# A change to a kernel

A Trainium2 kernel in raw Bass. Each change is traced through the code before it is run; then its result is given, and at the end why.

## The inputs

The reference program's inputs, by name, type and shape:

~~~text
x: float32 [4, 512, 256]
ctx_1024: float32 [4, 64, 256]
mask_Bx1xS2_ik0: int32 [4, 1, 64]
g_xattn: float32 [1]
g_ffn: float32 [1]
L0_xattn_WQ: float32 [256, 256]
L0_xattn_bQ: float32 [256]
L0_xattn_WK: float32 [256, 256]
L0_xattn_bK: float32 [256]
L0_xattn_WV: float32 [256, 256]
L0_xattn_bV: float32 [256]
L0_xattn_WO: float32 [256, 256]
L0_xattn_bO: float32 [256]
L0_ffn_w_gate: float32 [256, 8]
L0_ffn_b_gate: float32 [8]
L0_ffn_W1: float32 [8, 256, 1024]
L0_ffn_b1: float32 [8, 1024]
L0_ffn_W2: float32 [8, 1024, 256]
L0_ffn_b2: float32 [8, 256]
~~~

## The kernel

This version passes the check below. Parts that the changes do not touch are left out, as marked.

~~~python
from contextlib import ExitStack
import numpy as np
import concourse.bass as bass
from concourse import mybir
F32 = mybir.dt.float32
F16 = mybir.dt.float16
BF16 = mybir.dt.bfloat16
I32 = mybir.dt.int32
ALU = mybir.AluOpType
ACT = mybir.ActivationFunctionType
AX = mybir.AxisListType
P = 128
B, S, D = 4, 512, 256
KEYS = 64
HEADS, DK = 16, 16
DC = D // P
N = B * S
TILES = N // P
TPB = S // P
PAIRS = HEADS // 2
PVW = 2 * DK + 2
E, F = 8, 1024
FC = F // P
HALF = F // 2
SLOTS = TILES + E - 1
NONE = N
EPS = 1e-5
POOL_CUTS = 4
PSC = 4096.0
WSC = 16.0
CHUNKS = 2 * E
PLACE = 4 * F
MAGIC = 12582912.0
QUAD = 32
BCH = (F + D) // 2
BROWS = 2 * QUAD + E
C_ID = 0
C_BLK = C_ID + P
C_EM8 = C_BLK + P // DK
C_K128 = C_EM8 + E
C_VAL = C_K128 + TILES
C_ECOL = C_VAL + TILES
C_SLOT = C_ECOL + 1
C_END = C_SLOT + SLOTS
H_UP = 0
H_ONE = H_UP + P
H_IOTA = H_ONE + P
H_END = H_IOTA + P
def flamingo_block(nc, x, ctx, mask_row, mask_col, gates, wq, wk, wv, wo, bias_cols, bias_rows,
                   w_gate, b_gate, w1, w2, b12, c32, c16, out):
    x1_dram = nc.dram_tensor("x1_rows", (N, D), F32, kind="Internal").ap()
    with ExitStack() as stack:
        def sb(name, shape, dt=F32):
            return stack.enter_context(nc.sbuf_tensor(name, shape, dt))
        def sem(name):
            return stack.enter_context(nc.semaphore(name))
        weights = sb("weights", [P, (CHUNKS + 1) * PLACE], F16)
        w_parts = weights[:, :].rearrange("p (t n f) -> p t n f", n=4, f=F)
        w_raw = weights[:, :].bitcast(F32).rearrange("p (t n f) -> p t n f", n=2, f=F)
        stage = sb("stage", [P, TILES * D + B * DC * HALF])
        x_sb = stage[:, 0:TILES * D].rearrange("p (t d) -> p t d", d=D)
        k_blk = stage[:, TILES * D:].rearrange("p (b c n) -> p b c n", b=B, c=DC)
        residual = stage[:, 0:SLOTS * D].rearrange("p (a d) -> p a d", d=D)
# ... lines 64 to 74 left out
        bq4 = sb("bq4", [P, DC])
        bo_g = sb("bo_g", [P, D])
        mcol_i = sb("mcol_i", [P, B], I32)
        mcol = sb("mcol", [P, B])
# ... lines 79 to 88 left out
        wv_sb = work_c[:, 2 * D:4 * D].rearrange("p (c d) -> p c d", c=DC)
        rows = w_raw[:, CHUNKS, 0, :]
        k_t = rows[:, 0:2 * D].rearrange("p (c b k) -> p c b k", c=DC, b=B)
        k_m = rows[:, 2 * D:4 * D].rearrange("p (c b k) -> p c b k", c=DC, b=B)
# ... lines 93 to 96 left out
        inv_keys = sb("inv_keys", [P, B])
        early = w_raw[:, CHUNKS, 1, :]
        v_tmp = early[:, :].rearrange("p (b d) -> p b d", b=B)
        x_stats = early[:, 0:TILES * 6].rearrange("p (t n) -> p t n", n=6)
# ... lines 101 to 133 left out
        slot_is = sb("slot_is", [BROWS, SLOTS])
        slot_at = sb("slot_at", [P, SLOTS], I32)
        pos = sb("pos", [P, TILES])
        slot_a = sb("slot_a", [P, TILES])
# ... lines 138 to 153 left out
        ps = stack.enter_context(nc.psum_tensor("ps", [P, 8 * 512], F32))
        def bank(n, count=1):
            return ps[:, 512 * n:512 * (n + count)]
# ... lines 157 to 162 left out
        LOGIT = PAIRS * PVW
# ... lines 164 to 174 left out
        w1_scaled = sem("w1_scaled")
        w1_hi_made = sem("w1_hi_made")
        w1_lo_made = sem("w1_lo_made")
        w2_hi_made = sem("w2_hi_made")
        w2_lo_made = sem("w2_lo_made")
        b12_zeroed = sem("b12_zeroed")
        b12_loaded = sem("b12_loaded")
        b12_step = sem("b12_step")
# ... lines 183 to 189 left out
        kv_ready = sem("kv_ready")
        keys_mixed = sem("keys_mixed")
        keys_spread = sem("keys_spread")
        tanh_ready = sem("tanh_ready")
        bq4_ready = sem("bq4_ready")
        bo_ready = sem("bo_ready")
        var_ready = sem("var_ready")
        std_ready = sem("std_ready")
        xn_ready = sem("xn_ready")
        xb_ready = sem("xb_ready")
        turned_x = sem("turned_x")
        copied_x = sem("copied_x")
# ... lines 202 to 255 left out
        def tile(t):
            return not isinstance(t, int) or 0 <= t < TILES
        def pipeline1(eng, step):
            for i in range(-2, FULL1[0]):
                step(i)
            with eng.Fori(*FULL1) as i:
                step(i)
            for i in range(FULL1[1], TILES + 2):
                step(i)
        FULL3 = (1, 1 + (SLOTS - 4) // 2 * 2)
        def slot(a):
            return not isinstance(a, int) or 0 <= a < SLOTS
        def pipeline3(eng, step):
            for a in range(-3, FULL3[0]):
                step(a, a % 2)
            with eng.Fori(*FULL3, 2) as a:
                for n in range(2):
                    step(a + n, (FULL3[0] + n) % 2)
            for a in range(FULL3[1], SLOTS):
                step(a, a % 2)
        def wait_past(eng, s, value):
            if not isinstance(value, int) or value > 0:
                eng.wait_ge(s, value)
        def spread_keys(eng, b):
            for c in range(DC):
                ins = eng.tensor_tensor(
                    k_blk[:, b, c, :].rearrange("p (h k) -> p h k", k=KEYS),
                    k_m[:, c, b, :].unsqueeze(1).to_broadcast([P, P // DK, KEYS]),
                    c32_sb[:, C_BLK:C_BLK + P // DK].unsqueeze(2).to_broadcast([P, P // DK, KEYS]),
                    ALU.mult)
            return ins
        @block.sync
        def _(sp):
            for n in range(B):
                sp.dma_start(x_sb[:, n * TPB:(n + 1) * TPB, :],
                             x[n * S:(n + 1) * S, :].rearrange("(t p) d -> p t d", p=P)
                             ).then_inc(x_loaded[n], 16)
            def load_weights(t):
                sp.dma_start(w_raw[:, t + 1, 0, :], w1[bass.ds(t * P, P), :]).then_inc(w1_loaded, 16)
                sp.dma_start(w_raw[:, t + 1, 1, :].rearrange("p (f d) -> p f d", d=D),
                             w2[bass.ds(t * HALF, HALF), :].rearrange("(f p) d -> p f d", p=P)
                             ).then_inc(w2_loaded, 16)
            def last_weights_loaded(t):
                sp.wait_ge(w1_loaded, 16 * t)
                sp.wait_ge(w2_loaded, 16 * t)
            def store_rows(t):
                sp.wait_ge(x1_made, t + 1)
                sp.dma_start(x1_dram[bass.ds(t * P, P), :], x1_now[:, :]).then_inc(x1_stored, 16)
            sp.wait_ge(kv_loaded, 48)
            sp.wait_ge(small_loaded, 144)
            sp.wait_ge(wqo_loaded, 32)
            load_weights(0)
            last_weights_loaded(1)
            load_weights(1)
            sp.wait_ge(kv_ready, 1)
            sp.wait_ge(keys_spread, B - 1)
            with sp.Fori(0, TILES - 2) as t:
                last_weights_loaded(t + 2)
                load_weights(t + 2)
                store_rows(t)
            store_rows(TILES - 2)
            store_rows(TILES - 1)
            sp.wait_ge(x1_stored, 16 * TILES)
        @block.gpsimd
        def _(pool):
            pool.wait_ge(keys_mixed, DC)
            for b in range(1, B):
                spread_keys(pool, b).then_inc(keys_spread, 1)
            pool.wait_ge(bo_ready, 1)
            with pool.Fori(0, TILES) as t:
                pool.wait_ge(xn_ready, t + 1)
                pool.tensor_tensor(x_sb[:, t, :], x_sb[:, t, :], bo_g[:, :], ALU.add
                                   ).then_inc(xb_ready, 1)
                pool.wait_ge(w1_hi_made, t + 1)
                for q in range(POOL_CUTS):
                    cols = slice(q * F // POOL_CUTS, (q + 1) * F // POOL_CUTS)
                    ins = pool.tensor_tensor(w_parts[:, t, 1, cols], w_raw[:, t + 1, 0, cols],
                                             w_parts[:, t, 0, cols], ALU.subtract)
                ins.then_inc(w1_lo_made, 1)
            pool.memset(b12_f[:, :], 0.0).then_inc(b12_zeroed, 1)
            pool.wait_ge(b12_zeroed, 1)
            for n in range(2):
                cols = slice(n * BCH, (n + 1) * BCH)
                wait_past(pool, b12_step, 6 * n)
                for q in range(3):
                    pool.dma_start(b12_f[q * QUAD:q * QUAD + E, :], b12[:, cols]).then_inc(b12_loaded, 16)
                pool.wait_ge(b12_loaded, 48 * (n + 1))
                if (n + 1) * BCH == F + D:
                    pool.tensor_scalar(b12_f[:, F - n * BCH:], b12_f[:, F - n * BCH:], WSC, None, ALU.mult
                                       ).then_inc(b2_scaled, 1)
                    pool.wait_ge(b2_scaled, 1)
                pool.tensor_copy(b12_rows[:, cols], b12_f[:, :]).then_inc(b12_step, 1)
                pool.wait_ge(b12_step, 6 * n + 1)
                pool.tensor_tensor(b12_f[:, :], b12_f[:, :], b12_rows[:, cols], ALU.subtract
                                   ).then_inc(b12_step, 1)
                pool.wait_ge(b12_step, 6 * n + 2)
                pool.tensor_copy(b12_part[:, :], b12_f[:, :]).then_inc(b12_step, 1)
                pool.wait_ge(b12_step, 6 * n + 3)
                pool.tensor_copy(b12_rows[QUAD:2 * QUAD, cols], b12_part[QUAD:2 * QUAD, :]
                                 ).then_inc(b12_step, 1)
                pool.wait_ge(b12_step, 6 * n + 4)
                pool.tensor_tensor(b12_f[:, :], b12_f[:, :], b12_part[:, :], ALU.subtract
                                   ).then_inc(b12_step, 1)
                pool.wait_ge(b12_step, 6 * n + 5)
                pool.tensor_copy(b12_rows[2 * QUAD:BROWS, cols], b12_f[2 * QUAD:BROWS, :]
                                 ).then_inc(b12_step, 1)
            pool.wait_ge(b12_step, 12)
            last_row = pool.to_reg(N - 1)
            pool.wait_ge(idx_ready, 1)
            pool.wait_ge(x1_stored, 16 * TILES)
            def gather(g):
                wait_past(pool, gathered, 16 * g)
                pool.indirect_dma_start(residual[:, g, :], None, x1_dram,
                                        bass.IndirectOffsetOnAxis(ap=idx_in[:, g:g + 1], axis=0)
                                        ).then_inc(gathered, 16)
            AHEAD = 4
            for g in range(AHEAD):
                gather(g)
            for a in range(SLOTS):
                if a + AHEAD < SLOTS:
                    gather(a + AHEAD)
                pool.wait_ge(y_ready, a + 1)
                pool.indirect_dma_start(out, bass.IndirectOffsetOnAxis(ap=idx_out[:, a:a + 1], axis=0),
                                        y_rows[:, :], None, bounds_check=last_row, oob_is_err=False
                                        ).then_inc(scattered, 16)
            pool.wait_ge(scattered, 16 * SLOTS)
        @block.scalar
        def _(act):
            act.dma_start(ctx_sb, ctx.rearrange("(r p) d -> p r d", p=P)).then_inc(kv_loaded, 16)
            act.dma_start(c32_sb[:, :], c32).then_inc(small_loaded, 16)
            act.dma_start(wk_sb, wk.rearrange("(c p) d -> p c d", p=P)).then_inc(kv_loaded, 16)
            act.dma_start(wv_sb, wv.rearrange("(c p) d -> p c d", p=P)).then_inc(kv_loaded, 16)
            act.dma_start(gates_sb[:, :], gates.partition_broadcast(P)).then_inc(small_loaded, 16)
            act.dma_start(bcol_sb[:, :], bias_cols).then_inc(small_loaded, 16)
            act.dma_start(brow_sb[:, :, :], bias_rows.partition_broadcast(P)).then_inc(small_loaded, 16)
            act.dma_start(mrow_i[:, :], mask_row.partition_broadcast(P)).then_inc(small_loaded, 16)
            act.dma_start(mcol_i[:, :], mask_col).then_inc(small_loaded, 16)
            act.dma_start(c16_sb[:, :], c16).then_inc(small_loaded, 16)
            act.dma_start(bg_sb[:, :], b_gate.partition_broadcast(P)).then_inc(small_loaded, 16)
            act.dma_start(wg_sb[:, :, :], w_gate.rearrange("(c p) e -> p c e", p=P)
                          ).then_inc(small_loaded, 16)
            act.dma_start(wq_sb[:, :, :], wq.rearrange("(c p) d -> p c d", p=P)).then_inc(wqo_loaded, 16)
            act.dma_start(wo_sb[:, :, :], wo.rearrange("(c p) d -> p c d", p=P)).then_inc(wqo_loaded, 16)
            def load_sqrt():
                nc.scalar.activation(unused[:, :], c16_sb[:, H_ONE:H_ONE + 1], ACT.Sqrt)
            act.wait_ge(var_ready, 1)
            nc.scalar.activation(rstd[:, :], rstd[:, :], ACT.Sqrt).then_inc(std_ready, 1)
            act.wait_ge(small_loaded, 144)
            nc.scalar.activation(tanh_g[:, :], gates_sb[:, :], ACT.Tanh).then_inc(tanh_ready, 1)
            act.wait_ge(ctx_turned, 1)
            nc.scalar.activation(ctx_t, ps_x.rearrange("p (c r) -> p c r", c=DC), ACT.Copy
                                 ).then_inc(ctx_copied, 1)
            act.wait_ge(k_made, 1)
            for c in range(DC):
                nc.scalar.activation(k_t[:, c, :, :].rearrange("p b k -> p (b k)"),
                                     ps_out[:, c * D:(c + 1) * D], ACT.Identity,
                                     bias=bcol_sb[:, DC + c:DC + c + 1]).then_inc(k_copied, 1)
            act.wait_ge(bq4_ready, 1)
            def step(i):
                if tile(i - 1):
                    act.wait_ge(turned_o, i)
                    nc.scalar.activation(attn_t[:, :, :].rearrange("p c t -> p (c t)"),
                                         ps_q[:, 0:D], ACT.Copy).then_inc(copied_o, 1)
# ... lines 419 to 440 left out
                if tile(i):
                    wait_past(act, w1_lo_made, i)
                    act.wait_ge(w1_scaled, i + 1)
                    nc.scalar.activation(w_parts[:, i, 0, :], w_raw[:, i + 1, 0, :], ACT.Copy
                                         ).then_inc(w1_hi_made, 1)
                    wait_past(act, w2_lo_made, i)
                    act.wait_ge(w2_loaded, (i + 1) * 16)
                    nc.scalar.activation(w_parts[:, i, 2, :], w_raw[:, i + 1, 1, :], ACT.Copy, scale=WSC
                                         ).then_inc(w2_hi_made, 1)
            pipeline1(act, step)
# ... lines 451 to 456 left out
            act.wait_ge(slots_ready, 2)
            def step3(a, odd):
                if slot(a + 1):
                    wait_past(act, y_made, a)
                    for h in range(2):
                        cols = slice(h * HALF, (h + 1) * HALF)
                        act.wait_ge(h_made, (a + 1) * 2 + h + 1)
                        nc.scalar.activation(h_hi[:, 1 - odd, cols], ps_h[1 - odd][:, cols], ACT.Relu
                                             ).then_inc(h_hi_made, 1)
                if slot(a + 2):
                    act.wait_ge(turned3, a + 3)
                    nc.scalar.activation(xt3[:, odd, 0, :, :].rearrange("p c t -> p (c t)"), ps_x[:, 0:D],
                                         ACT.Copy).then_inc(xt_hi_ready, 1)
                    nc.scalar.activation(select[:, a + 2, :], c16_sb[0:BROWS, H_ONE:H_ONE + P], ACT.Copy,
                                         scale=slot_is[:, bass.ds(a + 2, 1)]).then_inc(select_ready, 1)
                if slot(a + 3):
                    act.wait_ge(var3, a + 4)
                    nc.scalar.activation(std3[:, :], std3[:, :], ACT.Sqrt).then_inc(std3_ready, 1)
            pipeline3(act, step3)
        @block.vector
        def _(dve):
            steps = {prep: 0, route: 0}
            def link(s, ins):
                steps[s] += 1
                ins.then_inc(s, 1)
                dve.wait_ge(s, steps[s])
            nc.vector.memset(v_blk[:, :, :, :], 0.0).then_inc(prep, 1)
# ... lines 484 to 486 left out
            for t in range(TILES):
                if t % TPB == 0:
                    dve.wait_ge(x_loaded[t // TPB], 16)
                ins = nc.vector.bn_stats(x_stats[:, t, :], x_sb[:, t, :])
            link(prep, ins)
            for t in range(TILES):
                ins = nc.vector.bn_aggr(mean_var[:, t, :], x_stats[:, t, :])
            link(prep, ins)
            nc.vector.tensor_scalar(rstd[:, :], mean_var[:, :, 1], EPS, None, ALU.add
                                    ).then_inc(var_ready, 1)
            dve.wait_ge(small_loaded, 144)
# ... lines 498 to 502 left out
            dve.wait_ge(tanh_ready, 1)
            nc.vector.tensor_scalar(bo_g[:, :], brow_sb[:, 1, :], tanh_g[:, 0:1], None, ALU.mult
                                    ).then_inc(bo_ready, 1)
            dve.wait_ge(ctx_copied, 1)
            nc.vector.tensor_copy(
                ctx_t2.rearrange("p c b i k -> p (c b) i k"),
                ctx_t.rearrange("p c r -> p (c r)").rearrange("p (n k) -> p n k", k=KEYS).unsqueeze(2).to_broadcast([P, DC * B, 2, KEYS])
            ).then_inc(ctx_copied, 1)
            link(prep, nc.vector.tensor_reduce(n_keys[:, :], mrow[:, :, :], AX.X, ALU.add))
            link(prep, nc.vector.reciprocal(inv_keys[:, :], n_keys[:, :]))
            dve.wait_ge(k_copied, DC)
            for c in range(DC):
                link(prep, nc.vector.tensor_tensor(k_m[:, c, :, :], k_t[:, c, :, :], mrow[:, :, :], ALU.mult))
            link(prep, nc.vector.tensor_reduce(k_sum[:, :], k_m[:, :, :, :].rearrange("p c b k -> p (c b) k"),
                                               AX.X, ALU.add))
            for c in range(DC):
                link(prep, nc.vector.tensor_tensor(k_mean[:, c, :], k_sum[:, c * B:(c + 1) * B],
                                                   inv_keys[:, :], ALU.mult))
            link(prep, nc.vector.tensor_scalar(mrow[:, :, :], mrow[:, :, :], -1.0, 1.0, ALU.mult, ALU.add))
            for c in range(DC):
                link(prep, nc.vector.tensor_tensor(
                    k_t[:, c, :, :], mrow[:, :, :],
                    k_mean[:, c, :].unsqueeze(2).to_broadcast([P, B, KEYS]), ALU.mult))
                ins = nc.vector.tensor_tensor(k_m[:, c, :, :], k_m[:, c, :, :], k_t[:, c, :, :], ALU.add)
                ins.then_inc(keys_mixed, 1)
            dve.wait_ge(keys_mixed, DC)
            spread_keys(nc.vector, 0)
            dve.wait_ge(v_made, 1)
            link(prep, nc.vector.tensor_tensor(
                v_tmp[:, :, :], ps_pt.rearrange("p (b d) -> p b d", b=B),
                brow_sb[:, 0, :].unsqueeze(1).to_broadcast([P, B, D]), ALU.add))
            for i in range(2):
                half = slice(i * KEYS, (i + 1) * KEYS)
                m = mcol[half, :].unsqueeze(2).unsqueeze(3)
                nc.vector.tensor_tensor(
                    v_blk[half, :, :, i * DK:(i + 1) * DK],
                    v_tmp[half, :, :].rearrange("p b (j i d) -> p b j i d", i=2, d=DK)[:, :, :, i, :],
                    m.to_broadcast([KEYS, B, PAIRS, DK]), ALU.mult)
                ins = nc.vector.tensor_copy(
                    v_blk[half, :, :, 2 * DK + i],
                    mcol[half, :].unsqueeze(2).to_broadcast([KEYS, B, PAIRS]))
            ins.then_inc(kv_ready, 1)
            dve.wait_ge(std_ready, 1)
            link(prep, nc.vector.reciprocal(rstd[:, :], rstd[:, :]))
            def normalise(t):
                nc.vector.tensor_scalar(xn[:, :], x_sb[:, t, :], mean_var[:, t, 0:1],
                                        rstd[:, bass.ds(t, 1)], ALU.subtract, ALU.mult
                                        ).then_inc(xn_ready, 1)
            normalise(0)
            def step(i):
# ... lines 553 to 562 left out
                if tile(i + 1):
# ... lines 564 to 568 left out
                    nc.vector.tensor_tensor(shifted[:, :].rearrange("p (h k) -> p h k", k=KEYS), s,
                                            row_max[:, :].unsqueeze(2).to_broadcast([P, HEADS, KEYS]),
                                            ALU.subtract).then_inc(shift_made, 1)
                if tile(i):
                    dve.wait_ge(w1_loaded, (i + 1) * 16)
                    nc.vector.tensor_scalar(w_raw[:, i + 1, 0, :], w_raw[:, i + 1, 0, :], WSC, None,
                                            ALU.mult).then_inc(w1_scaled, 1)
                if tile(i - 1):
                    dve.wait_ge(w2_hi_made, i)
                    nc.vector.scalar_tensor_tensor(w_parts[:, i - 1, 3, :], w_raw[:, i, 1, :], WSC,
                                                   w_parts[:, i - 1, 2, :], ALU.mult, ALU.subtract
                                                   ).then_inc(w2_lo_made, 1)
                if tile(i - 1):
                    dve.wait_ge(out_made, i)
                    dve.wait_ge(xb_ready, i)
                    wait_past(dve, x1_stored, 16 * (i - 1))
                    nc.vector.scalar_tensor_tensor(
                        x1_now[:, :], ps_out[:, 0:D], tanh_g[:, 0:1], x_sb[:, i - 1, :],
                        ALU.mult, ALU.add).then_inc(x1_made, 1)
                    dve.wait_ge(x1_made, i)
                    nc.vector.bn_stats(stats[:, :], x1_now[:, :]).then_inc(x1_stats, 1)
# ... lines 590 to 594 left out
                if tile(i - 1):
# ... lines 596 to 599 left out
                    nc.vector.tensor_scalar(xc[:, :], x1_now[:, :], mv[:, 0:1],
                                            None, ALU.subtract).then_inc(xc_ready, 1)
                    nc.vector.tensor_copy(var2[:, bass.ds(i - 1, 1)], mv[:, 1:2]).then_inc(var_kept, 1)
            pipeline1(dve, step)
            dve.wait_ge(var_kept, TILES)
            nc.vector.tensor_scalar(r_t[:, :], var2[:, :], EPS, None, ALU.add
                                    ).then_inc(var2_ready, 1)
            dve.wait_ge(std2_ready, 1)
            link(route, nc.vector.reciprocal(r_t[:, :], r_t[:, :]))
            dve.wait_ge(logits_made, TILES)
            def by_tile(v):
                return v.unsqueeze(2).to_broadcast([P, TILES, E])
            def by_expert(v):
                return v.unsqueeze(1).to_broadcast([P, TILES, E])
            link(route, nc.vector.tensor_tensor(r_a[:, :, :], ps_logits, by_tile(r_t[:, :]), ALU.mult))
            link(route, nc.vector.tensor_tensor(r_a[:, :, :], r_a[:, :, :], by_expert(bg_sb[:, :]), ALU.add))
            link(route, nc.vector.tensor_reduce(r_u[:, :], r_a[:, :, :], AX.X, ALU.max))
            nc.vector.tensor_tensor(r_b[:, :, :], r_a[:, :, :], by_tile(r_u[:, :]), ALU.subtract
                                    ).then_inc(lshift_ready, 1)
            link(route, nc.vector.tensor_tensor(r_a[:, :, :], r_a[:, :, :], by_tile(r_u[:, :]), ALU.is_equal))
# ... lines 620 to 626 left out
            dve.wait_ge(lexp_ready, 1)
            link(route, nc.vector.tensor_reduce(r_t[:, :], r_b[:, :, :], AX.X, ALU.add))
            link(route, nc.vector.reciprocal(prob[:, :], r_t[:, :]))
            dve.wait_ge(rank_made, 1)
            dve.wait_ge(onehot_ready, 1)
            link(route, nc.vector.tensor_copy(n_tok[:, :], ps_rank[:, TILES, :]))
            link(route, nc.vector.tensor_tensor(
                cmp_k[:, :, :], n_tok[:, :].unsqueeze(2).to_broadcast([P, E, TILES]),
                c32_sb[:, C_K128:C_K128 + TILES].unsqueeze(1).to_broadcast([P, E, TILES]), ALU.is_gt))
            link(route, nc.vector.tensor_reduce(n_tiles[:, :], cmp_k[:, :, :], AX.X, ALU.add))
            link(route, nc.vector.tensor_tensor_scan(ends[:, :], c16_sb[:, H_ONE:H_ONE + E], n_tiles[:, :],
                                                     0.0, ALU.mult, ALU.add))
            link(route, nc.vector.tensor_tensor(base[:, :], ends[:, :], n_tiles[:, :], ALU.subtract))
            link(route, nc.vector.tensor_scalar(base[:, :], base[:, :], float(P), None, ALU.mult))
            link(route, nc.vector.tensor_tensor(r_a[:, :, :], ps_rank[:, 0:TILES, :], by_expert(base[:, :]), ALU.add))
            link(route, nc.vector.tensor_tensor(r_a[:, :, :], r_a[:, :, :], onehot[:, 0:TILES, :], ALU.mult))
            link(route, nc.vector.tensor_reduce(pos[:, :], r_a[:, :, :], AX.X, ALU.add))
            link(route, nc.vector.tensor_scalar(slot_a[:, :], pos[:, :], 1.0 / P, -(P - 1) / (2.0 * P),
                                                ALU.mult, ALU.add))
            link(route, nc.vector.tensor_scalar(slot_a[:, :], slot_a[:, :], MAGIC, MAGIC, ALU.add, ALU.subtract))
            link(route, nc.vector.scalar_tensor_tensor(slot_b[:, :], slot_a[:, :], -float(P), pos[:, :],
                                                       ALU.mult, ALU.add))
            link(route, nc.vector.tensor_tensor(
                pick_a[:, :, :], slot_a[:, :].unsqueeze(2).to_broadcast([P, TILES, SLOTS]),
# ... lines 651 to 658 left out
            link(route, nc.vector.tensor_tensor(
                cmp_s[:, :, :], c32_sb[:, C_SLOT:C_SLOT + SLOTS].unsqueeze(2).to_broadcast([P, SLOTS, E]),
                ends[:, :].unsqueeze(1).to_broadcast([P, SLOTS, E]), ALU.is_ge))
            link(route, nc.vector.tensor_reduce(slot_e[:, :], cmp_s[:, :, :], AX.X, ALU.add))
            link(route, nc.vector.tensor_scalar(slot_e[:, :], slot_e[:, :], float(E - 1), None, ALU.min))
            nc.vector.tensor_scalar(slot_is[:, :], slot_e[0:BROWS, :], c32_sb[0:BROWS, C_ECOL:C_ECOL + 1],
                                    WSC, ALU.is_equal, ALU.mult).then_inc(slots_ready, 1)
            nc.vector.tensor_scalar(slot_at[:, :], slot_e[:, :], 2.0 * PLACE, None, ALU.mult
                                    ).then_inc(slots_ready, 1)
            dve.wait_ge(idx_made, 1)
            link(route, nc.vector.tensor_scalar(table[:, 0, :], ps_table[:, 0:SLOTS], float(NONE), None, ALU.add))
            link(route, nc.vector.tensor_copy(idx_out[:, :], table[:, 0, :]))
            nc.vector.tensor_scalar(idx_in[:, :], table[:, 0, :], float(N - 1), None, ALU.min
                                    ).then_inc(idx_ready, 1)
            link(route, nc.vector.tensor_copy(p_parts[:, 0, :], prob[:, :]))
            link(route, nc.vector.tensor_tensor(prob[:, :], prob[:, :], p_parts[:, 0, :], ALU.subtract))
            link(route, nc.vector.tensor_scalar(prob[:, :], prob[:, :], PSC, None, ALU.mult))
            link(route, nc.vector.tensor_copy(p_parts[:, 1, :], prob[:, :]))
            link(route, nc.vector.tensor_tensor(p_parts[:, 2, :], prob[:, :], p_parts[:, 1, :], ALU.subtract))
            for n in range(3):
                nc.vector.tensor_tensor(
# ... lines 680 to 683 left out
            link(route, nc.vector.tensor_copy(table[:, 1:4, :].rearrange("p n a -> p (n a)"),
                                              ps_table[:, SLOTS:4 * SLOTS]))
            link(route, nc.vector.tensor_tensor(table[:, 2, :], table[:, 2, :], table[:, 3, :], ALU.add))
            link(route, nc.vector.scalar_tensor_tensor(table[:, 1, :], table[:, 2, :], 1.0 / PSC, table[:, 1, :],
                                                       ALU.mult, ALU.add))
            nc.vector.tensor_scalar(gate_p[:, :], table[:, 1, :], tanh_g[:, 1:2], 1.0 / (WSC * WSC),
                                    ALU.mult, ALU.mult
                                    ).then_inc(gate_p_ready, 1)
            dve.wait_ge(gate_p_ready, 1)
            def step3(a, odd):
                def low_of_hidden(h):
                    cols = slice(h * HALF, (h + 1) * HALF)
                    dve.wait_ge(h_hi_made, (a + 1) * 2 + h + 1)
                    nc.vector.scalar_tensor_tensor(h_lo[:, 1 - odd, cols], ps_h[1 - odd][:, cols], 0.0,
                                                   h_hi[:, 1 - odd, cols], ALU.max, ALU.subtract
                                                   ).then_inc(h_lo_made, 1)
                if slot(a + 3):
                    dve.wait_ge(gathered, (a + 4) * 16)
                    nc.vector.bn_stats(stats[:, :], residual[:, a + 3, :]).then_inc(st3, 1)
                    dve.wait_ge(st3, a + 4)
                if slot(a + 1):
                    low_of_hidden(0)
                    low_of_hidden(1)
                if slot(a + 2):
                    dve.wait_ge(xt_hi_ready, a + 3)
                    nc.vector.tensor_tensor(xt3[:, odd, 1, :, :].rearrange("p c t -> p (c t)"), ps_x[:, 0:D],
                                            xt3[:, odd, 0, :, :].rearrange("p c t -> p (c t)"), ALU.subtract
                                            ).then_inc(xt_lo_ready, 1)
                if slot(a + 3):
                    nc.vector.bn_aggr(mv[:, :], stats[:, :]).then_inc(ag3, 1)
                    dve.wait_ge(ag3, a + 4)
                    nc.vector.tensor_scalar(std3[:, :], mv[:, 1:2], EPS, None, ALU.add).then_inc(var3, 1)
                    dve.wait_ge(std3_ready, a + 4)
                    nc.vector.reciprocal(rstd3[:, :], std3[:, :]).then_inc(rs3, 1)
                    dve.wait_ge(rs3, a + 4)
                    if not isinstance(a, int) or a + 3 > 0:
                        dve.wait_ge(turned3, a + 3)
                    nc.vector.tensor_scalar(xn[:, :], residual[:, a + 3, :], mv[:, 0:1], rstd3[:, :],
                                            ALU.subtract, ALU.mult).then_inc(xn3_ready, 1)
                if slot(a):
                    dve.wait_ge(y_made, a + 1)
                    wait_past(dve, scattered, a * 16)
                    nc.vector.scalar_tensor_tensor(y_rows[:, :], ps_y[:, 0:D], gate_p[:, bass.ds(a, 1)],
                                                   residual[:, a, :], ALU.mult, ALU.add
                                                   ).then_inc(y_ready, 1)
            pipeline3(dve, step3)
        @block.tensor
        def _(pe):
# ... lines 732 to 753 left out
            def step(i):
                if isinstance(i, int) and i == 1:
                    pe.wait_ge(keys_spread, B - 1)
                if tile(i + 1):
                    pe.wait_ge(q_copied, (i + 2) * DC)
# ... lines 759 to 768 left out
                if tile(i + 2) or tile(i - 2):
                    if tile(i + 2):
                        pe.wait_ge(xn_ready, i + 3)
                        for c in range(DC):
                            mm = pe.transpose(ps_x[:, c * P:(c + 1) * P], xn[:, c * P:(c + 1) * P], ident)
# ... lines 774 to 786 left out
                    pe.wait_ge(copied_o, i)
                    for c in range(DC):
                        mm = pe.matmul(ps_out[:, 0:D], attn_t[:, c, :], wo_sb[:, c, :],
                                       start=(c == 0), stop=(c == DC - 1))
                    mm.then_inc(out_made, 1)
                if tile(i + 2) or tile(i - 2):
                    pe.wait_ge(copied_x, i + 3)
                if tile(i + 2):
                    for o in range(DC):
                        for c in range(DC):
                            mm = pe.matmul(ps_q[:, o * P:(o + 1) * P], wq_sb[:, c, o * P:(o + 1) * P],
                                           xt_pair[:, 0, c, :], start=(c == 0), stop=(c == DC - 1))
                    mm.then_inc(q_made, 1)
                if tile(i - 2):
                    if not tile(i - 1):
                        pe.wait_ge(attn_made, TILES)
                    for c in range(DC):
                        mm = pe.matmul(ps_logits[:, i - 2, :], xt_pair[:, 1, c, :], wg_sb[:, c, :],
                                       start=(c == 0), stop=(c == DC - 1))
                    mm.then_inc(logits_made, 1)
                if tile(i):
                    for j in range(PAIRS):
                        if j % (PAIRS // 2) == 0:
                            pe.wait_ge(copied_p, i * 2 + j // (PAIRS // 2) + 1)
                        mm = pe.matmul(ps_pv[:, j * PVW:(j + 1) * PVW], probs_t[:, j * P:(j + 1) * P],
                                       v_blk[:, i // TPB, j, :], start=True, stop=True)
                    mm.then_inc(pv_made, 1)
            pipeline1(pe, step)
            pe.wait_ge(onehot_ready, 1)
            flat = onehot[:, :, :].rearrange("p t e -> p (t e)")
            rank = ps_rank.rearrange("p t e -> p (t e)")
            pe.matmul(rank, c16_sb[:, H_UP:H_UP + P], flat, start=True, stop=False)
            for s in range(1, TILES + 1):
                mm = pe.matmul(rank[:, s * E:], c16_sb[:, H_ONE:H_ONE + P], flat[:, 0:(TILES + 1 - s) * E],
                               start=False, stop=(s == TILES))
            mm.then_inc(rank_made, 1)
            for t in range(TILES):
                pe.wait_ge(picks_ready, t + 2)
                mm = pe.matmul(ps_table[:, 0:SLOTS], pick_b[:, t, :], picked[:, t, 0, :],
                               start=(t == 0), stop=(t == TILES - 1))
            mm.then_inc(idx_made, 1)
            pe.wait_ge(ppicks_ready, 3)
            pe.wait_ge(idx_ready, 1)
            for t in range(TILES):
                mm = pe.matmul(ps_table[:, SLOTS:4 * SLOTS], pick_b[:, t, :],
                               picked[:, t, 1:4, :].rearrange("p n a -> p (n a)"),
                               start=(t == 0), stop=(t == TILES - 1))
            mm.then_inc(ptable_made, 1)
            pe.wait_ge(slots_ready, 2)
            pe.wait_ge(b12_step, 12)
            pe.wait_ge(w1_lo_made, E * DC)
            pe.wait_ge(w2_lo_made, E * 2)
            at = [pe.alloc_register(f"weights_at_{n}") for n in range(2)]
            def part(start, n, chunk, cols):
                return weights[:, bass.ds(start + (chunk * PLACE + n * F + cols.start), cols.stop - cols.start)]
            def step3(a, odd):
                if slot(a + 1):
                    pe.reg_load(at[1 - odd], slot_at[0:1, bass.ds(a + 1, 1)])
                    w = pe.snap(at[1 - odd], min_val=0, max_val=(E - 1) * 2 * PLACE)
                    pe.wait_ge(select_ready, a + 2)
                    pe.wait_ge(xt_hi_ready, a + 2)
                    pe.wait_ge(xt_lo_ready, a + 2)
                    wait_past(pe, h_lo_made, a * 2)
                    x_hi, x_lo = xt3[:, 1 - odd, 0, :, :], xt3[:, 1 - odd, 1, :, :]
                    for f in range(FC):
                        cols = slice(f * P, (f + 1) * P)
                        o = ps_h[1 - odd][:, cols]
                        pe.matmul(o, b12_rows[:, cols], select[:, a + 1, :], start=True, stop=False)
                        for c in range(DC):
                            w_hi, w_lo = part(w, 0, c, cols), part(w, 1, c, cols)
                            pe.matmul(o, w_hi, x_hi[:, c, :], start=False, stop=False)
                            pe.matmul(o, w_hi, x_lo[:, c, :], start=False, stop=False)
                            mm = pe.matmul(o, w_lo, x_hi[:, c, :], start=False, stop=(c == DC - 1))
                        if f % (FC // 2) == FC // 2 - 1:
                            mm.then_inc(h_made, 1)
                if slot(a + 2):
                    pe.wait_ge(xn3_ready, a + 3)
                    for c in range(DC):
                        mm = pe.transpose(ps_x[:, c * P:(c + 1) * P], xn[:, c * P:(c + 1) * P], ident)
                    mm.then_inc(turned3, 1)
                if slot(a):
                    w = pe.snap(at[odd], min_val=0, max_val=(E - 1) * 2 * PLACE)
                    wait_past(pe, y_ready, a)
                    y = ps_y[:, 0:D]
                    pe.matmul(y, select[:, a, :], b12_rows[:, F:F + D], start=True, stop=False)
                    for f in range(FC):
                        if f % (FC // 2) == 0:
                            pe.wait_ge(h_lo_made, a * 2 + f // (FC // 2) + 1)
                        chunk, col = f // (FC // 2), (f % (FC // 2)) * D
                        w_hi = part(w, 2, chunk, slice(col, col + D))
                        w_lo = part(w, 3, chunk, slice(col, col + D))
                        pe.matmul(y, h_hi[:, odd, f * P:(f + 1) * P], w_hi, start=False, stop=False)
                        pe.matmul(y, h_hi[:, odd, f * P:(f + 1) * P], w_lo, start=False, stop=False)
                        mm = pe.matmul(y, h_lo[:, odd, f * P:(f + 1) * P], w_hi,
                                       start=False, stop=(f == FC - 1))
                    mm.then_inc(y_made, 1)
            pe.wait_ge(gate_p_ready, 1)
            pipeline3(pe, step3)
def constants():
    c32 = np.zeros((P, C_END), np.float32)
    p = np.arange(P)
    c32[:, C_ID:C_ID + P] = np.eye(P)
    c32[:, C_BLK:C_BLK + P // DK] = p[:, None] // DK == np.arange(P // DK)
    c32[:, C_EM8:C_EM8 + E] = np.arange(E) - E
    c32[:, C_K128:C_K128 + TILES] = P * np.arange(TILES)
    c32[:, C_VAL:C_VAL + TILES] = p[:, None] + P * np.arange(TILES) - NONE
    c32[:, C_ECOL] = np.where(p % QUAD < E, p % QUAD, -1)
    c32[:, C_SLOT:C_SLOT + SLOTS] = np.arange(SLOTS)
    c16 = np.zeros((P, H_END), np.float16)
    c16[:, H_UP:H_UP + P] = p[:, None] < p
    c16[:, H_ONE:H_ONE + P] = 1
    c16[:, H_IOTA:H_IOTA + P] = p
    return c32, c16
def kernel(**inputs):
    import concourse.bacc as bacc
    from concourse.bass_utils import run_bass_kernel_spmd
    a = {k: np.asarray(v) for k, v in inputs.items()}
    pre, ffn = "L0_xattn_", "L0_ffn_"
    mask = a["mask_Bx1xS2_ik0"].reshape(B, KEYS)
    c32, c16 = constants()
    arrays = {
        "x": a["x"].reshape(N, D),
        "ctx": a["ctx_1024"].reshape(B * KEYS, D),
        "mask_row": mask.reshape(B * KEYS),
        "mask_col": np.concatenate([mask.T, mask.T]),
        "gates": np.concatenate([a["g_xattn"], a["g_ffn"]]),
        "wq": a[pre + "WQ"], "wk": a[pre + "WK"], "wv": a[pre + "WV"], "wo": a[pre + "WO"],
        "bias_cols": np.concatenate([a[pre + "bQ"].reshape(DC, P), a[pre + "bK"].reshape(DC, P)]).T,
        "bias_rows": np.stack([a[pre + "bV"], a[pre + "bO"]]),
        "w_gate": a[ffn + "w_gate"], "b_gate": a[ffn + "b_gate"],
        "w1": a[ffn + "W1"].reshape(E * D, F), "w2": a[ffn + "W2"].reshape(E * F, D),
        "b12": np.concatenate([a[ffn + "b1"], a[ffn + "b2"]], axis=1),
        "c32": c32, "c16": c16,
    }
    arrays = {k: np.ascontiguousarray(v) for k, v in arrays.items()}
    nc = bacc.Bacc("TRN2", target_bir_lowering=False, num_devices=1)
    aps = [nc.dram_tensor(k, v.shape, mybir.dt.from_np(v.dtype), kind="ExternalInput").ap()
           for k, v in arrays.items()]
    out = nc.dram_tensor("out", (N, D), F32, kind="ExternalOutput").ap()
    flamingo_block(nc, *aps, out)
    r = run_bass_kernel_spmd(nc, [arrays], core_ids=[0])
    return r.results[0]["out"].reshape(B, S, D)
~~~

## The check

Each version is built for the chip and then run in the instruction-level simulator with its race detector on. The run must end, and the outputs must be finite and agree with the reference within bounds. A version can fail by a data race, a semaphore race, a deadlock, NaN or inf, wrong values, a read of memory that it has not written, or a refusal by the build. The simulator fills memory that was never written with NaN and refuses most reads of bytes that still belong to an earlier tile. The race detector takes semaphore waits and drains, with what follows from them, as order. Queue order serves between TensorE's matmuls and transposes, except in the row-tile case below; on another engine it does not order a compute instruction's write after an earlier compute instruction's read, whatever the distance. It also counts as data races, when nothing orders them, two engines on one PSUM bank and 32-partition quadrant, reads included; two matmuls from different row tiles of one tiling mode into one bank and quadrant; and two Pool instructions in which different Q7 cores both read or both write the same 16 partitions, the cores being counted from each operand's start partition. A wait on an engine's compute instruction covers its earlier compute instructions. Most reads of SBUF or PSUM bytes last written under another tensor's name are refused, padding included.

## Change 1, to the kernel above

~~~diff
--- before.py
+++ after.py
@@ -318,20 +318,6 @@
             sp.wait_ge(x1_stored, 16 * TILES)
         @block.gpsimd
         def _(pool):
-            pool.wait_ge(keys_mixed, DC)
-            for b in range(1, B):
-                spread_keys(pool, b).then_inc(keys_spread, 1)
-            pool.wait_ge(bo_ready, 1)
-            with pool.Fori(0, TILES) as t:
-                pool.wait_ge(xn_ready, t + 1)
-                pool.tensor_tensor(x_sb[:, t, :], x_sb[:, t, :], bo_g[:, :], ALU.add
-                                   ).then_inc(xb_ready, 1)
-                pool.wait_ge(w1_hi_made, t + 1)
-                for q in range(POOL_CUTS):
-                    cols = slice(q * F // POOL_CUTS, (q + 1) * F // POOL_CUTS)
-                    ins = pool.tensor_tensor(w_parts[:, t, 1, cols], w_raw[:, t + 1, 0, cols],
-                                             w_parts[:, t, 0, cols], ALU.subtract)
-                ins.then_inc(w1_lo_made, 1)
             pool.memset(b12_f[:, :], 0.0).then_inc(b12_zeroed, 1)
             pool.wait_ge(b12_zeroed, 1)
             for n in range(2):
@@ -360,6 +346,20 @@
                 pool.tensor_copy(b12_rows[2 * QUAD:BROWS, cols], b12_f[2 * QUAD:BROWS, :]
                                  ).then_inc(b12_step, 1)
             pool.wait_ge(b12_step, 12)
+            pool.wait_ge(keys_mixed, DC)
+            for b in range(1, B):
+                spread_keys(pool, b).then_inc(keys_spread, 1)
+            pool.wait_ge(bo_ready, 1)
+            with pool.Fori(0, TILES) as t:
+                pool.wait_ge(xn_ready, t + 1)
+                pool.tensor_tensor(x_sb[:, t, :], x_sb[:, t, :], bo_g[:, :], ALU.add
+                                   ).then_inc(xb_ready, 1)
+                pool.wait_ge(w1_hi_made, t + 1)
+                for q in range(POOL_CUTS):
+                    cols = slice(q * F // POOL_CUTS, (q + 1) * F // POOL_CUTS)
+                    ins = pool.tensor_tensor(w_parts[:, t, 1, cols], w_raw[:, t + 1, 0, cols],
+                                             w_parts[:, t, 0, cols], ALU.subtract)
+                ins.then_inc(w1_lo_made, 1)
             last_row = pool.to_reg(N - 1)
             pool.wait_ge(idx_ready, 1)
             pool.wait_ge(x1_stored, 16 * TILES)
@@ -839,9 +839,12 @@
             at = [pe.alloc_register(f"weights_at_{n}") for n in range(2)]
             def part(start, n, chunk, cols):
                 return weights[:, bass.ds(start + (chunk * PLACE + n * F + cols.start), cols.stop - cols.start)]
+            def find_weights(a, odd):
+                pe.reg_load(at[odd], slot_at[0:1, bass.ds(a, 1)])
+            find_weights(0, 0)
+            find_weights(1, 1)
             def step3(a, odd):
                 if slot(a + 1):
-                    pe.reg_load(at[1 - odd], slot_at[0:1, bass.ds(a + 1, 1)])
                     w = pe.snap(at[1 - odd], min_val=0, max_val=(E - 1) * 2 * PLACE)
                     pe.wait_ge(select_ready, a + 2)
                     pe.wait_ge(xt_hi_ready, a + 2)
@@ -872,6 +875,8 @@
                     for f in range(FC):
                         if f % (FC // 2) == 0:
                             pe.wait_ge(h_lo_made, a * 2 + f // (FC // 2) + 1)
+                        if f == FC // 2 and slot(a + 2):
+                            find_weights(a + 2, odd)
                         chunk, col = f // (FC // 2), (f % (FC // 2)) * D
                         w_hi = part(w, 2, chunk, slice(col, col + D))
                         w_lo = part(w, 3, chunk, slice(col, col + D))
~~~

### Trace

1. Hunks in order.
   - Pool, removed: `wait_ge(keys_mixed, DC)`, the three `spread_keys` calls (`k_blk`, `keys_spread`), `wait_ge(bo_ready, 1)` and the 16-trip loop (`x_sb`, `w_parts[.., 1]`, `xb_ready`, `w1_lo_made`).
   - Pool, added: the same block after `pool.wait_ge(b12_step, 12)`. The b12 work (`b12_f`, `b12_part`, `b12_rows`) now runs first.
   - PE: `find_weights` loads `at[0]` and `at[1]` before the pipeline, and the load inside the hidden part goes.
   - PE: halfway through the y loop of slot a, `find_weights(a + 2, odd)` rewrites `at[odd]`.

2. Can the earlier b12 block wait for something behind it? Its waits are on `b12_zeroed`, `b12_loaded`, `b2_scaled` and `b12_step`, all raised by its own instructions. For n=0 it waits 48, then steps 1 to 5, and the sixth increment gives 6. For n=1, `wait_past(.., 6)` passes at 6, then 96 for the loads, then 7 to 11, and finally 12. The scale branch runs only at n=1 (2·640 = 1280). No cycle starts here.

3. Do others now starve? SP waits `keys_spread` 3 before weight trip 2, while Pool needs `keys_mixed` 2, which comes from DVE. The printed DVE prefix asks for no later Pool work before that. PE waits `keys_spread` at step 1, and ACT waits `w1_lo_made` i only after earlier trips. The Pool trips keep their order, 0 to 15, with `w1_hi_made` t+1, so only time is lost.

4. Which waits did the b12 block lose? It stood behind `keys_mixed` 2, `bo_ready` 1, `xn_ready` 16 and `w1_hi_made` 16. The question is whether `b12_f`, `b12_part` or `b12_rows` share bytes with phase-one data. Their definitions are in left-out lines. The printed views of `weights`, `stage` and the last chunk name none of them. Sharing would turn the early memset or DMAs into a race, but no printed line shows it.

5. Are the b12 writes ordered among themselves? The memset is waited on before the DMAs. The three DMAs write partitions 0-7, 32-39 and 64-71, which are disjoint, and 48 covers them. Each arithmetic result is waited on before use. The second loads wait for step 6, the last reader of `b12_f`. PE still waits `b12_step` 12 before using `b12_rows`.

6. Moved block against later Pool work: does `gather` overwrite a `residual` byte that `x_sb` or `k_blk` still needs? The gather waits `idx_ready` and `x1_stored` 256, as before. Store 15 follows `x1_made` 16, which follows `xb_ready` 16. Keys also lie under slots 16 to 22 of `residual`, and their reads by PE precede `out_made` 16 in issue, hence `x1_made`. Protected.

7. Is `slot_at` written before the preloads? `pe.wait_ge(slots_ready, 2)` stands ahead of `at = [...]`, and the DVE increments come from `slot_is` and then `slot_at`. The second covers both, and `slot_at` has no later writer. The int32 operand is the one loaded before.

8. Slot and parity: SLOTS is 23, and FULL3 is (1, 19).
   - a=-1, odd 1: the hidden part snaps `at[0]`, slot 0.
   - a=0, odd 0: the hidden part snaps `at[1]`, slot 1. The y part snaps `at[0]`, then loads slot 2 there.
   - a=1, odd 1: the hidden part snaps `at[0]`, slot 2. The y part uses slot 1, then loads slot 3.
   - a=10: hidden takes slot 11 from `at[1]`, loaded at a=9. The y part takes slot 10, then loads 12.
   - a=18, the last step inside the Fori, loads slot 20. a=20 loads 22, and a=21 is stopped by `slot(23)`. a=22 uses `at[0]` with slot 22.
   No index passes 22.

9. Does the rewrite at f=4 spoil `w` for f=4 to 7? `w = pe.snap(at[odd], ...)` precedes it. A snapped value is the one meant to survive a register being rewritten, whereas one built straight from the register goes stale. The second-half addresses use that snapshot. If `snap` made no copy, chunk 1 would come from the wrong expert and values would differ. The mechanism is not printed, yet its purpose points to a copy.

10. PE sequence: the load sits between matmuls of one open accumulation in `ps_y`. It is sequencer work, touches no PSUM and raises nothing. The `h_lo_made` wait at f=4 remains ahead of it.

11. The counts, parities and waits close. The riskiest new access is the `at[odd]` rewrite, closed by the `pe.snap` line before it. The unseen placement of the b12 buffers remains the main reserve, since a shared byte would be met as a data race at the early memset. The forecast, on the printed lines, is a pass.

Verdict before the run: it passes the check (chance of passing: 60 in 100).

### Result

The version passed the check.

## Why change 1 passed

A near version failed with a data race:

~~~text
RaceCondition: Serialization hazard (Pool instruction with Q7 core 0 reading SBUF partitions 64-79 then Pool instruction with Q7 core 4 reading SBUF partitions 64-79): the earlier instruction is Pool instruction #25 and engine Pool is only synchronized with Pool instructions through #24 when the current instruction issues; two Q7 cores both reading, or both writing, the same 16 SBUF partitions at the same time can corrupt data and hang the Pool engine (seen on trn2 hardware). Make the Pool engine wait for the earlier instruction's completion before it issues the current one.
Earlier instruction:
[cut]
~~~

From that version to this one:

~~~diff
--- before.py
+++ after.py
@@ -346,4 +346,5 @@
                 pool.tensor_copy(b12_rows[2 * QUAD:BROWS, cols], b12_f[2 * QUAD:BROWS, :]
                                  ).then_inc(b12_step, 1)
+            pool.wait_ge(b12_step, 12)
             pool.wait_ge(keys_mixed, DC)
             for b in range(1, B):
@@ -360,5 +361,4 @@
                                              w_parts[:, t, 0, cols], ALU.subtract)
                 ins.then_inc(w1_lo_made, 1)
-            pool.wait_ge(b12_step, 12)
             last_row = pool.to_reg(N - 1)
             pool.wait_ge(idx_ready, 1)
~~~

The rule comes from the check and the message: two Pool instructions in which different Q7 cores read the same 16 partitions must be ordered by a wait or an explicit drain, with cores counted from each operand's start partition. The move makes `spread_keys` the neighbour of the b12 tail. The last b12 copy reads `b12_f[2 * QUAD:BROWS, :]`, partitions 64 to 71, so core 0 serves the group 64-79. `spread_keys` reads `k_m` and the block constants from partition 0, so core 4 serves that group.

The line that separates them is `pool.wait_ge(b12_step, 12)`, since the twelfth increment is on that copy. The near version had this wait after the `Fori` loop. Before `spread_keys` its last b12 wait was `pool.wait_ge(b12_step, 6 * n + 5)`, value 11, and `pool.wait_ge(keys_mixed, DC)` does not imply the last b12 copy's completion. The message fits: core 0 then core 4, both reading 64-79, with Pool synchronised only through #24. The listing is cut, but beyond what value 11 covers the moved wait adds only the last b12 copy, so #25 is that copy; the later one is most likely the first `spread_keys` instruction, the next Pool compute instruction in the code.

In the original kernel the same wait followed the copy directly, and `spread_keys` ran earlier. The register change also holds: `w = pe.snap(at[odd], ...)` is taken before `find_weights(a + 2, odd)` rewrites the register.

On a chip. No chip run of this version is shown, and a pass in the simulator leaves that open.

The trace in hindsight. The forecast was right. Its pass rests on steps 2 to 9: the b12 increments reach 12, the slots reach 22 with matching parity, and the snapshot precedes the rewrite. None of them tests the Q7 cores at the new boundary. Step 1 places the moved block after `pool.wait_ge(b12_step, 12)`, yet the trace never uses that wait as the guard between a start at partition 64 and one at 0, and step 11 names the `at[odd]` rewrite as the riskiest access instead.

Step 4 rested on left-out buffer definitions; the clean run shows no race reported there. Step 6 partly rested on unprinted PE key reads. Step 9 guessed that `snap` copies; the correct values support it in the simulator.

To carry over. When Pool work is moved, check the Pool instructions before each new boundary against those after it, not only the two that meet there: if the operands of two of them start at different partitions and different Q7 cores both read or both write the same 16 partitions, a wait that implies the earlier one's completion or an explicit drain must stand between them. A wait on another engine's semaphore that does not imply the Pool instruction's completion does not serve.
